# A change to a kernel

A Trainium2 kernel in raw Bass. Each change is traced through the code before it is run; then its result is given, and at the end why.

## The inputs

From the reference program:

~~~python
kernel_name = 'mk_adj_ffn_d2_adj_r2_ed9d74'
~~~

The reference program's inputs, by name, type and shape:

~~~text
x: float32 [16, 512, 128]
adj: float32 [16, 512, 512]
L0_gnn_W: float32 [128, 128]
L0_gnn_b: float32 [128]
L0_ffn_weight: float32 [128, 128]
L0_ffn_bias: float32 [128]
L1_gnn_w_se: float32 [3, 128]
L1_gnn_b_se: float32 [3]
L1_gnn_conv1_w: float32 [128, 128, 1]
L1_gnn_bn1_g: float32 [128]
L1_gnn_bn1_b: float32 [128]
L1_gnn_bn1_m: float32 [128]
L1_gnn_bn1_v: float32 [128]
L1_gnn_conv2_w: float32 [128, 128, 17]
L1_gnn_bn2_g: float32 [128]
L1_gnn_bn2_b: float32 [128]
L1_gnn_bn2_m: float32 [128]
L1_gnn_bn2_v: float32 [128]
L1_gnn_w_msg: float32 [128, 128]
L1_gnn_b_msg: float32 [128]
L1_gnn_w_ih: float32 [384, 256]
L1_gnn_b_ih: float32 [384]
L1_gnn_w_hh: float32 [384, 128]
L1_gnn_b_hh: float32 [384]
L1_ffn_ln_w: float32 [128]
L1_ffn_ln_b: float32 [128]
L1_ffn_W: float32 [128, 128]
L1_ffn_b: float32 [128]
~~~

## The kernel

This version passes the check below. Parts that the changes do not touch are left out, as marked.

~~~python
from contextlib import ExitStack
import concourse.bass as bass
from concourse import mybir
# ... lines 4 to 9 stand in the diff
P = 128
B, N, C = 16, 512, 128
NT = N // P
TAPS = 17
# ... lines 14 to 18 left out
ITERS = 30
STEP = 0.01
GT = 8
GROUPS = B * NT // GT
GN = GT * P
NSE = 3
# ... lines 25 to 38 stand in the diff
def settle(eng, passed):
    eng.sem_inc(passed, 1)
def tiles(ap):
    return ap.rearrange("p (t c) -> p t c", c=C)
def phases(ap):
    return ap.rearrange("p (m s) -> p s m", s=2)
def spread(col, n, width):
    return col.rearrange("p (t o) -> p t o", o=1).broadcast_to([P, n, width])
def build(nc, x, adj, w0, b0, wf, bf, w_se, b_se, conv1_w, bn1, conv2_w, bn2, w_msg, b_msg,
          w_ih, b_ih, w_hh, b_hh, ln_w, ln_b, w1, b1, out):
    with ExitStack() as ctx:
        def sb(name, shape, dt=F32):
            return ctx.enter_context(nc.sbuf_tensor(name, shape, dt))
        def sem(name):
            return ctx.enter_context(nc.semaphore(name))
# ... lines 54 to 67 stand in the diff
        def split(name, shape):
            return sba(name + "_h", shape, F32R), sba(name + "_l", shape, F32R)
        work = sba("work", [P, 20 * N])
        def piece(first, count):
            return work[:, first * N:(first + count) * N]
# ... lines 73 to 76 left out
        nat = tiles(work[:, 12 * N + C * TAPS:20 * N])
        N_W0, N_WF, N_W1, N_MSG, N_IH, N_HH, N_CONV1, N_SE = 0, 1, 2, 3, 4, 10, 13, 14
# ... lines 79 to 123 left out
        t_ring = [sb(f"t_ring{r}", [P, GN])[:] for r in range(2)]
        u_ring = [sb(f"u_ring{r}", [P, GN])[:] for r in range(2)]
        g_ring = [sb(f"g_ring{r}", [P, GN])[:] for r in range(4)]
        h_ring = [sb(f"h_ring{r}", [P, GN])[:] for r in range(4)]
        g_ring += [sb(f"g_ring{r}", [P, GN])[:] for r in range(4, GROUPS)]
        psum = ctx.enter_context(nc.psum_tensor("psum", [P, 8, N], F32))
# ... lines 130 to 136 stand in the diff
        s_const = sem("s_const")
        s_ident = sem("s_ident")
        s_fold = sem("s_fold")
# ... lines 140 to 143 left out
        s_wturn0 = sem("s_wturn0")
        s_wfull = sem("s_wfull")
        s_wturn = sem("s_wturn")
        s_whigh = sem("s_whigh")
        s_wlow = sem("s_wlow")
# ... lines 149 to 155 stand in the diff
        s_adjt_odd = sem("s_adjt_odd")
        s_deg = sem("s_deg")
        s_dinv = sem("s_dinv")
# ... lines 159 to 190 left out
        s_conv_pre = sem("s_conv_pre")
# ... lines 192 to 199 left out
        s_x_nmp_lo = sem("s_x_nmp_lo")
# ... lines 201 to 203 left out
        s_r = sem("s_r")
        s_z_ps = sem("s_z_ps")
        s_z = sem("s_z")
# ... lines 207 to 214 left out
        s_x3 = sem("s_x3")
        f_mm = sem("f_mm")
        f_tanh = sem("f_tanh")
        f_u = sem("f_u")
        f_silu = sem("f_silu")
# ... lines 220 to 228 stand in the diff
        f_half = sem("f_half")
        f_out_half = sem("f_out_half")
        s_store = sem("s_store")
# ... lines 232 to 257 left out
        FILLS = 8
        SUM_FILLS = 2
        sum_nat = [tiles(conv_pre[:]), tiles(n_act[:])]
        def embedding():
            at = 3 * C
# ... lines 263 to 277 left out
        def slots(eng, slot, first=EARLY, apart=1):
            for k in range(first, GROUPS):
                slot(0, k)
            for it in range(1, apart):
                for k in range(GROUPS):
                    slot(it, k)
            with eng.Fori(apart, ITERS) as it:
                for k in range(GROUPS):
                    slot(it, k)
            for k in range(GROUPS):
                slot(ITERS, k)
        def loaded(c, q):
            return (c + 2 - q) * 16
        def later(b):
# ... lines 292 to 301 stand in the diff
            if k >= lag:
                if isinstance(it, int) and it == ITERS:
                    return None
                return it, k - lag, it * GROUPS + (k - lag)
            if isinstance(it, int) and it == 0:
                return None
            return it - 1, k - lag + GROUPS, (it - 1) * GROUPS + (k - lag + GROUPS)
        @block.sync
        def _(sp):
# ... lines 311 to 318 left out
            for dst, src in ((nat[:, N_W0, :], w0), (nat[:, N_WF, :], wf),
                             (bcol[:, B0:B0 + 1], col(b0)), (bcol[:, BF:BF + 1], col(bf))):
                sp.dma_start(dst, src).then_inc(s_first, 16)
            for dst, src in weights:
                sp.dma_start(dst, src).then_inc(s_wload, 16)
            for row, v in ((lnw_row, ln_w), (lnb_row, ln_b), (bmsg_row, b_msg)):
                sp.dma_start(row[:], v.rearrange("(o c) -> o c", o=1).broadcast_to([P, C])).then_inc(s_small, 16)
# ... lines 326 to 332 left out
            for k in range(GROUPS - 1):
                sp.wait_ge(f_out, k + 1)
                sp.dma_start(out_dram[:, GT * k:GT * k + GT, :], y_all[:, GT * k:GT * k + GT, :]).then_inc(s_store, 16)
            for h in range(2):
                part = slice(B * NT - GT + NT * h, B * NT - GT + NT * h + NT)
                sp.wait_ge(f_out_half, h + 1)
                sp.dma_start(out_dram[:, part, :], y_all[:, part, :]).then_inc(s_store, 16)
            sp.wait_ge(s_store, 16 * (GROUPS + 1))
        @block.gpsimd
        def _(pool):
# ... lines 343 to 345 left out
            def vectors():
# ... lines 347 to 349 left out
                def link(ins):
                    count[0] += 1
                    ins.then_inc(s_chain, 1)
                    pool.wait_ge(s_chain, count[0])
# ... lines 354 to 358 left out
                pool.tensor_tensor(pair(SH1), pair(BE1), pair(U0), ALU.subtract)
                link(pool.tensor_tensor(pair(S0), pair(BR), pair(HR), ALU.add))
                pool.tensor_scalar(pair(RZB), pair(S0), 0.5, None, ALU.mult)
                pool.tensor_scalar(bcol[:, HNB:HNB + 1], bcol[:, HN:HN + 1], 0.5, None, ALU.mult).then_inc(s_vectors, 1)
            def rstd(w, n):
                pool.wait_ge(s_stat[w], n + 1)
                settle(pool, s_passed_pool)
                pool.tensor_scalar(ln_ve[:, w, :], ln_stat[:, w, :, 2], 1.0 / C, EPS, ALU.mult, ALU.add).then_inc(s_rs[w], 1)
                pool.wait_ge(s_rs[w], 2 * n + 1)
                pool.tensor_tensor(ln_rs[:, w, :], ln_ve[:, w, :], half_neg[:, 0:NT], ALU.pow).then_inc(s_rs[w], 1)
# ... lines 369 to 390 stand in the diff
                    pool.wait_ge(s_h1, 2 * b + 1)
                    if c is not None:
                        pool.wait_ge(s_xs, c + 1)
                    inner = slice(EDGE, EDGE + INNER)
                    odd = phases(h_full[:])[:, 1, inner]
                    for k in range(2):
                        even = phases(h_full[:, 2 * k:2 * k + 2 * (EDGE + INNER)])[:, 0, inner]
                        ins = pool.tensor_tensor(diff[:, k, inner], even, odd, ALU.subtract)
                    ins.then_inc(s_diff, 1)
                    pool.wait_ge(s_diff_hi, b + 1)
                    pool.tensor_tensor(diff_s[1][:, :, inner], diff[:, :, inner], diff_s[0][:, :, inner].bitcast(F32),
                                       ALU.subtract).then_inc(s_diff_lo, 1)
                    for w in range(2):
                        pool.wait_ge(s_emb_sg, 2 * b + w + 1)
                        pool.tensor_tensor(emb_f[w][0][:], emb_f[w][0][:], emb_f[w][1][:], ALU.mult).then_inc(s_emb_v, 1)
                if b is None and c is not None:
                    pool.wait_ge(s_wload, 16 * NWEIGHTS)
                    pool.wait_ge(s_xs, 1)
                    for k in range(SUM_FILLS):
                        even, odd = (conv2_nat[:, :, 8 * k + h:8 * k + h + 7:2].rearrange("p i t -> p t i") for h in range(2))
                        pool.tensor_tensor(sum_nat[k], even, odd, ALU.add).then_inc(s_sums, 1)
# ... lines 412 to 419 left out
                        pool.wait_ge(s_norm[1], c + 1)
                    edges(b, p, 0)
# ... lines 422 to 429 stand in the diff
                    rstd(2, c)
                if l1:
                    pool.wait_ge(s_x_conv, 2 * b + 2)
                    wait(pool, s_z_ps, b)
# ... lines 434 to 443 stand in the diff
                    pool.wait_ge(s_deg, 3 * d + 3)
                    wait(pool, s_x1, d)
                    pool.tensor_tensor(deg0[:, 2, :], deg0[:, 1, :], half_neg[:, 0:NT], ALU.pow).then_inc(s_dinv, 1)
                    pool.wait_ge(s_dinv, 2 * d + 1)
                    pool.tensor_tensor(dinv[:], deg0[:, 2, :], deg0[:, 0, :], ALU.mult).then_inc(s_dinv, 1)
            steps(pool, step)
            slots(pool, slot)
        @block.tensor
        def _(pe):
            def keep_awake(bk, count):
                for _ in range(count):
                    pe.matmul(bank[bk][:, 0:P], ident[:], ident[:], start=True, stop=True)
# ... lines 456 to 458 left out
            for j in range(2):
                m = pe.transpose(bank[CONV][:, C * j:C * j + C], nat[:, N_W0 + j, :], ident[:])
            m.then_inc(s_wturn0, 1)
            def spread_vectors():
                pe.wait_ge(s_folded1, 1)
                pe.matmul(bank[TURN_A][0:KB, 0:C], b1_cols, ident[:], start=True, stop=True)
                for j in range(8):
                    m = pe.matmul(bank[TURN_A][0:KD, 2 * (C + j):2 * (C + j) + 1],
                                  emb_row[:, j, :, :].rearrange("o q i -> o (q i)")[:, 0:KD],
                                  ident[0:1, 0:1], start=True, stop=True)
                m.then_inc(s_rows, 1)
# ... lines 470 to 480 stand in the diff
                            src = nat[:, k - TAPS + N_IH, :]
                        else:
                            src, rows = nat[0:NSE, N_SE, :], NSE
                        m = pe.transpose(bank[CONV + f % 4][:, C * i:C * i + rows], src, ident[0:rows, 0:rows])
                    m.then_inc(s_wturn, 1)
            def turn_sums():
                for k in range(SUM_FILLS):
                    pe.wait_ge(s_sums, k + 1)
                    if k == 0:
                        pe.wait_ge(s_wlow, FILLS - 1)
                    else:
                        pe.wait_ge(s_whigh, FILLS)
# ... lines 493 to 508 left out
            def tokens(dst, lhs, weight, done):
                for t in range(NT):
                    m = pe.matmul(dst[:, C * t:C * t + C], lhs[:, P * t:P * t + P], w_full[:, weight, :], start=True, stop=True)
                m.then_inc(done, 1)
# ... lines 513 to 523 left out
            def step(b, p, c, d):
# ... lines 525 to 672 left out
                if l1:
                    pe.wait_ge(s_x_nmp, b + 1)
                    pe.wait_ge(s_x_nmp_lo, b + 1)
# ... lines 676 to 680 left out
                    product(bank[TURN_A], w(IH + 4), x_c, stop=False)
                    product(bank[TURN_A], w(IH + 5), x_n, start=False).then_inc(s_gin_ps, 1)
# ... lines 683 to 727 stand in the diff
            act.wait_ge(s_wturn0, 1)
            act.activation(w_full[:, W0:W0 + 2, :], tiles(bank[CONV])[:, 0:2, :], ACT.Copy).then_inc(s_wfull, 1)
            def vec(c):
                return bcol[:, c:c + 1]
            def weights_high(first, last):
                for f in range(first, last):
                    act.wait_ge(s_wturn, f + 1)
                    n = min(4, NSPLIT - 4 * f)
                    ins = act.activation(wt[0][:, 4 * f:4 * f + n, :], tiles(bank[CONV + f % 4])[:, 0:n, :], ACT.Copy)
                    if f == FILLS - 2:
                        ins = act.activation(parts_se(0), embedding(), ACT.Copy)
                    ins.then_inc(s_whigh, 1)
                if last < FILLS - 1:
# ... lines 741 to 747 stand in the diff
                for k in range(SUM_FILLS):
                    act.wait_ge(s_wturn, FILLS + k + 1)
                    act.activation(wsum[0][:, 4 * k:4 * k + 4, :], tiles(bank[DIST_A + k]), ACT.Copy).then_inc(s_whigh, 1)
            def adjt_even(c, q, mt):
# ... lines 752 to 754 left out
                act.activation(adj_t[q][:, mt, :], bank[TURN_A], ACT.Copy).then_inc(s_adjt_even, 1)
# ... lines 756 to 759 left out
            def silu(j, s):
                act.wait_ge(f_u, s + 1)
                act.activation(g_ring[j], u_ring[j % 2], ACT.Silu).then_inc(f_silu, 1)
            def tanh(it, k):
                if isinstance(it, int) and it == 0:
                    act.wait_ge(s_norm[3], GT // NT * (k + 1))
                    src = y_all[:, GT * k:GT * k + GT, :].rearrange("p t c -> p (t c)")
                else:
                    act.wait_ge(f_mm, (it - 1) * GROUPS + k + 1)
# ... lines 769 to 795 stand in the diff
            def candidate(b):
                act.wait_ge(s_n_pre, b)
                wait(act, s_upd, b - 1)
                act.activation(n_act[:], n_pre, ACT.Tanh, bias=vec(BN_)).then_inc(s_n, 1)
            def step(b, p, c, d):
# ... lines 801 to 803 left out
                if l1:
                    act.wait_ge(s_conv1, b + 1)
                    wait(act, s_conv2, b)
                    act.activation(h_full[:, HALO:HALO + N], bank[CHAN], ACT.Relu, bias=vec(SH1), scale=vec(SC1)).then_inc(s_h1, 1)
                    act.activation(h_odd[0][:, EDGE + 1:EDGE + INNER], phases(bank[CHAN])[:, 1, :], ACT.Relu,
                                   bias=vec(SH1), scale=vec(SC1)).then_inc(s_h1, 1)
                    act.wait_ge(s_diff, b + 1)
                    act.activation(diff_s[0][:, :, EDGE:EDGE + INNER], diff[:, :, EDGE:EDGE + INNER], ACT.Copy).then_inc(s_diff_hi, 1)
                    act.wait_ge(s_emb, b + 1)
                    wait(act, s_emb_lo, b)
                    for m in range(2):
                        for k in range(2):
                            j = 4 * m + 2 * k
                            ins = act.activation(emb_f[m][k][:], bank[CHAN][0:KD, :], ACT.Identity,
                                                 bias=emb_vec[:, j + 1:j + 2], scale=emb_vec[:, j:j + 1])
                        ins.then_inc(s_emb_sg, 1)
                        if m == 0 and ends(b, B - 1):
                            candidate(b)
                if later(b) and not ends(b, B - 1):
                    candidate(b)
                if l0:
                    act.wait_ge(s_q, c + 1)
                    wait(act, s_ffn, c)
                    act.activation(xh_t[:], bank[TURN_B], ACT.Copy).then_inc(s_xt[0], 1)
# ... lines 828 to 839 stand in the diff
                        act.wait_ge(s_emb_v, 2 * b + m + 1)
                        act.activation(emb[:], emb_f[m][0][:], ACT.Copy).then_inc(s_emb_hi, 1)
# ... lines 842 to 844 left out
                    if ends(b, B - 1):
                        silu(0, 0)
                        silu(1, 1)
                    exp(b, 0)
                    exp(b, 1)
                if l0:
# ... lines 851 to 854 left out
                    act.activation(xh_t[:], bank[TURN_X], ACT.Copy, bias=1.0).then_inc(s_xt[1], 1)
# ... lines 856 to 862 left out
                if l1:
                    act.wait_ge(s_conv_pre, b + 1)
                    wait(act, s_z_ps, b)
                    act.activation(x_conv[0][:], conv_pre[:], ACT.Relu, bias=vec(SH2)).then_inc(s_x_conv, 1)
                    act.wait_ge(s_x_conv, 2 * b + 1)
                    act.activation(conv_pre[:], conv_pre[:], ACT.Relu, bias=vec(SH2)).then_inc(s_x_conv, 1)
# ... lines 869 to 904 left out
        def _(dve):
            count = [0]
            def link(ins):
                count[0] += 1
                ins.then_inc(s_fold, 1)
                dve.wait_ge(s_fold, count[0])
            def vec(c):
                return bcol[:, c:c + 1]
            dve.memset(half_neg[:], -0.5)
            dve.memset(f_stat[:], C * EPS)
            dve.memset(ident[:], 1.0).then_inc(s_const, 1)
# ... lines 916 to 924 left out
            for j, t, value in EMB_CONST:
                ins = dve.memset(emb_row[:, j, :, NSE * t:NSE * t + NSE], value)
            link(ins)
            dve.wait_ge(s_first, 16 * 4)
            first = nat[:, N_W0:N_W0 + 2, :]
            link(dve.tensor_reduce(bcol[:, T0:T0 + 2], first, AX_X, ALU.add))
            link(dve.tensor_tensor(bcol[:, U0:U0 + 2], bcol[:, B0:B0 + 2], bcol[:, T0:T0 + 2], ALU.subtract))
            link(dve.tensor_scalar(bcol[:, T0:T0 + 2], bcol[:, U0:U0 + 2], 1.0 / C, None, ALU.mult))
            dve.tensor_tensor(first, first, spread(bcol[:, T0:T0 + 2], 2, C), ALU.add).then_inc(s_folded0, 1)
            def fold():
                w1_nat = nat[:, N_W1, :]
                dve.wait_ge(s_small, 16 * NSMALL)
                dve.wait_ge(s_wload, 16 * NWEIGHTS)
                link(dve.tensor_tensor(tmp_w, w1_nat, lnb_row, ALU.mult))
                dve.tensor_tensor(w1_nat, w1_nat, lnw_row, ALU.mult)
                link(dve.tensor_reduce(vec(FB1), tmp_w, AX_X, ALU.add))
                link(dve.tensor_reduce(vec(B0), w1_nat, AX_X, ALU.add))
# ... lines 942 to 950 stand in the diff
                    ins = dve.tensor_scalar(emb_row[:, j, :, NSE * t:NSE * t + NSE],
                                            emb_bias.rearrange("o (q i) -> o q i", q=1).broadcast_to([1, 4, NSE]),
                                            scale, None, ALU.mult)
                ins.then_inc(s_folded1, 1)
            def weights_low(first, last):
                for f in range(first, last):
                    dve.wait_ge(s_whigh, f + 1)
                    n = min(4, NSPLIT - 4 * f)
                    ins = dve.tensor_tensor(wt[1][:, 4 * f:4 * f + n, :], tiles(bank[CONV + f % 4])[:, 0:n, :],
                                            wt[0][:, 4 * f:4 * f + n, :].bitcast(F32), ALU.subtract)
                    if f == FILLS - 2:
                        ins = dve.tensor_tensor(parts_se(1), embedding(), parts_se(0).bitcast(F32), ALU.subtract)
                    ins.then_inc(s_wlow, 1)
            def sums_low():
                for k in range(SUM_FILLS):
                    dve.wait_ge(s_whigh, FILLS + k + 1)
                    dve.tensor_tensor(wsum[1][:, 4 * k:4 * k + 4, :], tiles(bank[DIST_A + k]),
                                      wsum[0][:, 4 * k:4 * k + 4, :].bitcast(F32), ALU.subtract).then_inc(s_wlow, 1)
# ... lines 969 to 972 left out
            def ready():
                dve.wait_ge(s_whigh, FILLS)
                dve.wait_ge(s_wlow, FILLS - 1)
# ... lines 976 to 989 left out
            def stats(w, n):
                settle(dve, s_passed_dve)
                for t in range(0, NT, 2):
                    ins = dve.bn_stats(ln_stat[:, w, t:t + 2, :].rearrange("p t v -> p (t v)"),
                                       x_tok[:, bass.ds(n * NT + t, 2), :].rearrange("p t c -> p c t"))
                ins.then_inc(s_stat[w], 1)
            def degree_sums(d, p):
                dve.wait_ge(s_in[p], loaded(d, p))
                wait(dve, s_dinv, 2 * d)
                dve.tensor_reduce(deg[:], adj_in[p], AX_X, ALU.add).then_inc(s_deg, 1)
# ... lines 1000 to 1002 left out
            def degree_parts(d):
                dve.wait_ge(s_deg, 3 * d + 1)
                dve.tensor_scalar(deg0[:, 0, :], deg[:], 0.0, None, ALU.not_equal).then_inc(s_deg, 1)
                dve.scalar_tensor_tensor(out=deg0[:, 1, :], in0=deg[:], scalar=0.0, in1=deg[:],
                                         op0=ALU.is_equal, op1=ALU.add).then_inc(s_deg, 1)
            def norm(w, n):
# ... lines 1009 to 1016 left out
                for t in range(NT):
                    dst = xh[:, t:t + 1, :] if w < 3 else y_all[:, bass.ds(n * NT + t, 1), :]
                    ins = dve.tensor_scalar(dst, x_tok[:, bass.ds(n * NT + t, 1), :], ln_stat[:, w, t, 1:2],
                                            ln_rs[:, w, t:t + 1], ALU.subtract, ALU.mult)
                ins.then_inc(s_norm[w], 1)
            def adjt_odd(c, q, mt):
                dve.wait_ge(s_adj_turned, 4 * c + mt + 1)
                wait(dve, s_edge_p, 2 * (c - 1))
                dve.tensor_copy(adj_t[q][:, mt, :], bank[TURN_B]).then_inc(s_adjt_odd, 1)
# ... lines 1026 to 1047 stand in the diff
                dve.wait_ge(f_tanh, s + 1)
                wait(dve, f_silu, s - 1)
                if isinstance(it, int) and it == 0:
                    src = y_all[:, group, :].rearrange("p t c -> p (t c)")
                else:
                    src = y_ps[k % 2].rearrange("p h n -> p (h n)")
                dve.scalar_tensor_tensor(out=u_ring[k % 2], in0=t_ring[k % 2], scalar=STEP, in1=src,
                                         op0=ALU.mult, op1=ALU.add).then_inc(f_u, 1)
            def last_half(h):
                part = slice(B * NT - GT + NT * h, B * NT - GT + NT * h + NT)
                dve.tensor_tensor(y_all[:, part, :], x_tok[:, part, :],
                                  y_ps[(GROUPS - 1) % 2][:, h, :].rearrange("p (t c) -> p t c", c=C), ALU.add).then_inc(f_out_half, 1)
            def residual(k):
                group = slice(GT * k, GT * k + GT)
                if k == GROUPS - 1:
                    dve.wait_ge(f_half, 1)
                    last_half(0)
                    dve.wait_ge(f_mm, ITERS * GROUPS)
                    last_half(1)
                    return
# ... lines 1068 to 1092 stand in the diff
                dve.scalar_tensor_tensor(out=phases(conv_pre[:]), in0=bank[CONV].rearrange("p (s m) -> p s m", s=2),
                                         scalar=vec(SC2), in1=phases(conv_pre[:]), op0=ALU.mult,
                                         op1=ALU.add).then_inc(s_conv_pre, 1)
            def step(b, p, c, d):
# ... lines 1097 to 1099 left out
                if l0:
# ... lines 1101 to 1103 left out
                    dve.scalar_tensor_tensor(out=xs[:], in0=xh[:], scalar=1.0, in1=spread(dinv[:], NT, C),
                                             op0=ALU.add, op1=ALU.mult).then_inc(s_xs, 1)
# ... lines 1106 to 1111 left out
                if l1:
# ... lines 1113 to 1115 left out
                    dve.tensor_tensor(h_odd[1][:, inner], phases(h_full[:])[:, 1, inner], h_odd[0][:, inner].bitcast(F32),
                                      ALU.subtract).then_inc(s_h1_lo, 1)
                if l1:
                    dve.wait_ge(s_msg, b + 1)
                    wait(dve, s_nmp, b)
                    dve.tensor_tensor(msg_tok[:], tiles(bank[TOK]),
                                      bmsg_row[:].rearrange("p (o c) -> p o c", o=1).broadcast_to([P, NT, C]),
                                      ALU.add).then_inc(s_msg_pre, 1)
                if isinstance(b, int) and b == 0:
                    split_bias()
                if later(b):
                    dve.wait_ge(s_r, b)
                    dve.wait_ge(s_gh_n, b)
                    wait(dve, s_n, b - 1)
                    dve.scalar_tensor_tensor(out=n_pre, in0=gate_r, scalar=1.0, in1=gh_n,
                                             op0=ALU.add, op1=ALU.mult).then_inc(s_rh, 1)
                    dve.wait_ge(s_rh, b)
                    dve.wait_ge(s_gin_ps, b)
                    dve.tensor_tensor(n_pre, n_pre, bank[TURN_A], ALU.add).then_inc(s_n_pre, 1)
                    if ends(b, B):
                        norm(3, B - 2)
                    dve.wait_ge(s_n, b)
                    wait(dve, s_back, b - 1)
                    dve.tensor_tensor(upd[:], xc[q][:], n_act[:], ALU.subtract).then_inc(s_x_less_n, 1)
                    dve.wait_ge(s_x_less_n, b)
                    dve.wait_ge(s_z, b)
                    dve.scalar_tensor_tensor(out=upd[:], in0=gate_z, scalar=1.0, in1=upd[:],
                                             op0=ALU.add, op1=ALU.mult).then_inc(s_z_part, 1)
                    dve.wait_ge(s_z_part, b)
# ... lines 1145 to 1155 stand in the diff
                    wait(dve, s_x_conv_lo, b)
                    dve.scalar_tensor_tensor(out=phases(conv_pre[:]),
                                             in0=bank[TURN_X][:, 0:N // 2].rearrange("p (s m) -> p s m", s=1).broadcast_to([P, 2, N // 2]),
                                             scalar=vec(SC2), in1=phases(xc[p][:]), op0=ALU.mult,
                                             op1=ALU.add).then_inc(s_common_read, 1)
                if l0:
                    dve.wait_ge(s_agg, c + 1)
                    dve.tensor_tensor(agg_tok[:], tiles(bank[TOK]), spread(dinv[:], NT, C), ALU.mult).then_inc(s_agg_scaled, 1)
                    dve.wait_ge(s_agg_scaled, c + 1)
                    dve.scalar_tensor_tensor(out=x_graph(c), in0=agg_tok[:], scalar=0.0, in1=x_graph(c),
                                             op0=ALU.max, op1=ALU.add).then_inc(s_x1, 1)
# ... lines 1167 to 1170 left out
                if l1:
                    dve.wait_ge(s_emb_hi, 2 * b + 2)
                    for m, emb, first, last in ((0, emb_m, 2, 4), (1, emb_n, 1, 2), (1, emb_n, 3, 4)):
                        rows = slice(QUAD * first, min(QUAD * last, KD))
                        ins = dve.tensor_tensor(emb[rows, :], emb_f[m][0][rows, :], emb[rows, :].bitcast(F32), ALU.subtract)
                    ins.then_inc(s_emb_lo, 1)
                if later(b):
                    dve.wait_ge(s_back, b)
                    dve.tensor_tensor(x_graph(b - 1), x_graph(b - 1), tiles(bank[TURN_X]), ALU.add).then_inc(s_x3, 1)
# ... lines 1180 to 1186 left out
                if ends(b, B - 1):
                    dve.wait_ge(s_x3, b)
# ... lines 1189 to 1193 left out
                if later(b) and not ends(b, B - 1):
                    dve.wait_ge(s_x3, b)
# ... lines 1196 to 1198 left out
                if l0:
                    dve.wait_ge(s_ffn, c + 1)
                    dve.tensor_tensor(x_graph(c), x_graph(c), tiles(bank[TOK]), ALU.add).then_inc(s_x2, 1)
# ... lines 1202 to 1205 left out
                if l1 and not ends(b, B - 1):
                    conv_sum(b)
                if ends(b, B - 1):
# ... lines 1209 to 1223 stand in the diff
                    weights_low(6, 7)
                if d is not None:
                    adjt_odd(d, p, 3)
# ... lines 1227 to 1230 left out
                if l1:
                    dve.wait_ge(s_x_nmp, b + 1)
                    wait(dve, s_z_ps, b)
                    dve.tensor_tensor(x_nmp[1][:], bank[CHAN], x_nmp[0][:].bitcast(F32), ALU.subtract).then_inc(s_x_nmp_lo, 1)
                if ends(b, B - 2):
# ... lines 1236 to 1243 stand in the diff
                    dve.wait_ge(s_xt[2], c + 1)
                    dve.tensor_tensor(xc_s[1][:], xc[q][:], xc_s[0][:].bitcast(F32), ALU.subtract).then_inc(s_xl, 1)
                if d is not None:
# ... lines 1247 to 1251 left out
            slots(dve, slot)
# ... lines 1253 to 1277 left out
~~~

## The check

Each version is built for the chip and then run in the instruction-level simulator with its race detector on. The run must end, and the outputs must be finite and agree with the reference within bounds. A version can fail by a data race, a semaphore race, a deadlock, NaN or inf, wrong values, a read of memory that it has not written, or a refusal by the build. The simulator fills memory that was never written with NaN and refuses most reads of bytes that still belong to an earlier tile. The race detector takes semaphore waits and drains, with what follows from them, as order. Queue order serves between TensorE's matmuls and transposes, except in the row-tile case below; on another engine it does not order a compute instruction's write after an earlier compute instruction's read, whatever the distance. It also counts as data races, when nothing orders them, two engines on one PSUM bank and 32-partition quadrant, reads included; two matmuls from different row tiles of one tiling mode into one bank and quadrant; and two Pool instructions in which different Q7 cores both read or both write the same 16 partitions, the cores being counted from each operand's start partition. A wait on an engine's compute instruction covers its earlier compute instructions. Most reads of SBUF or PSUM bytes last written under another tensor's name are refused, padding included.

## Change 1, to the kernel above

~~~diff
--- before.py
+++ after.py
@@ -4,6 +4,7 @@
 F32 = mybir.dt.float32
 BF16 = mybir.dt.bfloat16
 F32R = mybir.dt.float32r
+I32 = mybir.dt.int32
 ALU = mybir.AluOpType
 ACT = mybir.ActivationFunctionType
 AX_X = mybir.AxisListType.X
@@ -25,14 +26,20 @@
 QUAD = 32
 KD = 3 * QUAD + 3 * NSE
 KB = 2 * QUAD + 1
-LAG_S = 2
-LAG_V = 3
-LAG_P = 4
-LAG_A = 5
+LAG_S = 1
+LAG_P = 5
 LAG_T = 6
-ACT_TILES = (1, 1, 1, 1, 1, 1, 1, 1)
-DVE_TILES = (2, 2, 2, 2, 2, 2, 2, 2)
+PAIR = 2 * GT
+LAG_ROOT = 3
+BY_POWER = 4
+LINKS = 7
 EARLY = 7
+SEED_SLOPE = -0.5
+SEED = 1593424000.0 - 2.0 ** 31
+SHARE_2 = 0.5 ** (1.0 / 3.0)
+SHARE_1 = (SHARE_2 / 2.0) ** (1.0 / 3.0)
+SHARE_0 = (SHARE_1 / 2.0) ** (1.0 / 3.0)
+LESS = [3.0 * share * share for share in (SHARE_0, SHARE_1, SHARE_2)]
 def wait(eng, sem, count):
     if not isinstance(count, int) or count > 0:
         eng.wait_ge(sem, count)
@@ -54,14 +61,14 @@
         x_tok = sb("x_tok", [P, B * NT, C])
         y_all = sb("y_all", [P, B * NT, C])
         w1_t = sb("w1_t", [P, C])
-        w1c_t = sb("w1c_t", [P, C])
         ident = sb("ident", [P, P])
         ones_bf = sb("ones_bf", [KB, P], BF16)
         bias1 = sb("bias1", [KB, NT, C], BF16)
         half_neg = sb("half_neg", [P, 8])
         f_stat = sb("f_stat", [P, 4, 2, GT, 3])
-        f_var = sb("f_var", [P, 2, GT])
-        f_rs = sb("f_rs", [P, 4, GT])
+        f_var = sb("f_var", [P, BY_POWER, GT])
+        f_rs = sb("f_rs", [P, 2, PAIR])
+        f_share = sb("f_share", [P, PAIR])
         phase_a = ctx.enter_context(ExitStack())
         def sba(name, shape, dt=F32):
             return phase_a.enter_context(nc.sbuf_tensor(name, shape, dt))
@@ -130,7 +137,10 @@
         bank = [psum[:, i, :] for i in range(8)]
         TURN_A, TURN_B, TURN_X, TOK, CONV, CHAN, DIST_A, DIST_B = range(8)
         y_ps = [psum[:, 2 * r:2 * r + 2, :] for r in range(2)]
-        g_ps = [psum[:, 4 + 2 * r:6 + 2 * r, :] for r in range(2)]
+        g_ps = [psum[:, 4 + r:6 + r, :] for r in range(2)]
+        root = psum[:, 7, 0:5 * PAIR].rearrange("p (w t) -> p w t", t=PAIR)
+        VAR = 2
+        GUESS = [(1, 3), (0, 4)]
         s_first = sem("s_first")
         s_small = sem("s_small")
         s_wload = sem("s_wload")
@@ -149,7 +159,6 @@
         s_rows = sem("s_rows")
         s_rows_read = sem("s_rows_read")
         s_ready = sem("s_ready")
-        s_ones = sem("s_ones")
         s_in = [sem(f"s_in{p}") for p in range(2)]
         s_adj_turned = sem("s_adj_turned")
         s_adjt_even = sem("s_adjt_even")
@@ -220,9 +229,9 @@
         f_bn = sem("f_bn")
         f_v = sem("f_v")
         f_pow = sem("f_pow")
+        f_link = sem("f_link")
+        f_root = sem("f_root")
         f_norm = sem("f_norm")
-        f_norm_act = sem("f_norm_act")
-        f_norm_dve = sem("f_norm_dve")
         f_turn = sem("f_turn")
         f_state = sem("f_state")
         f_out = sem("f_out")
@@ -292,10 +301,10 @@
             return b is not None and not (isinstance(b, int) and b == 0)
         def exists(b):
             return b is not None and not (isinstance(b, int) and b == B)
-        def dve_norms(it, j):
-            return it * sum(n > 0 for n in DVE_TILES) + sum(n > 0 for n in DVE_TILES[:j])
-        def act_norms(it, j):
-            return it * sum(ACT_TILES) + sum(ACT_TILES[:j])
+        def both(j):
+            return j // 2 % 2
+        def pairs(i, j):
+            return i * (GROUPS // 2) + j // 2 - BY_POWER // 2
         def ends(b, last):
             return isinstance(b, int) and b == last
         def earlier(it, k, lag):
@@ -369,22 +378,24 @@
             def edges(b, p, mt):
                 pool.wait_ge(s_exp, 4 * b + mt + 1)
                 pool.tensor_tensor(edge[:, mt, :], edge[:, mt, :], adj_t[p][:, mt, :], ALU.mult).then_inc(s_edge_p, 1)
-            def power(i, j, s):
-                pool.wait_ge(f_v, s + 1)
-                wait(pool, f_norm_act, act_norms(i, j + 1) - sum(ACT_TILES) // 2)
-                pool.tensor_tensor(f_rs[:, j % 4, :], f_var[:, j % 2, :], half_neg[:, 0:GT], ALU.pow).then_inc(f_pow, 1)
-            def scale(j, s):
-                pool.wait_ge(f_pow, s + 1)
+            def power(j):
+                pool.wait_ge(f_v, j + 1)
+                half = slice(GT * (j % 2), GT * (j % 2) + GT)
+                pool.tensor_tensor(f_rs[:, both(j), half], f_var[:, j, :], half_neg[:, 0:GT], ALU.pow).then_inc(f_pow, 1)
+            def scale(i, j, s):
+                if isinstance(i, int) and i == 0 and j < BY_POWER:
+                    pool.wait_ge(f_pow, j + 1)
+                else:
+                    pool.wait_ge(f_root, pairs(i, j) + 1)
                 wait(pool, f_turn, s - 3)
-                t = GT - ACT_TILES[j] - DVE_TILES[j]
-                pool.tensor_tensor(tiles(h_ring[j % 4])[:, 0:t, :], tiles(g_ring[j])[:, 0:t, :],
-                                   spread(f_rs[:, j % 4, 0:t], t, C), ALU.mult).then_inc(f_norm, 1)
+                for h in (j % 2, 1 - j % 2):
+                    at = GT * (j % 2) + NT * h
+                    pool.tensor_tensor(tiles(h_ring[j % 4])[:, NT * h:NT * h + NT, :], tiles(g_ring[j])[:, NT * h:NT * h + NT, :],
+                                       spread(f_rs[:, both(j), at:at + NT], NT, C), ALU.mult).then_inc(f_norm, 1)
             def slot(it, k):
                 before = earlier(it, k, LAG_P)
                 if before is not None:
-                    i, j, s = before
-                    power(i, j, s)
-                    scale(j, s)
+                    scale(*before)
             def step(b, p, c, d):
                 l1 = exists(b)
                 if l1:
@@ -422,8 +433,8 @@
                 if later(b) and not ends(b, B - 1):
                     rstd(3, b - 1)
                 if ends(b, B):
-                    power(0, 2, 2)
-                    scale(2, 2)
+                    power(2)
+                    power(3)
                 if l1:
                     edges(b, p, 2)
                 if c is not None:
@@ -434,10 +445,10 @@
                     pool.tensor_tensor(x_conv[1][:], conv_pre[:], x_conv[0][:].bitcast(F32), ALU.subtract).then_inc(s_x_conv_lo, 1)
                 if ends(b, B - 1):
                     rstd(3, b - 1)
-                    power(0, 0, 0)
-                    scale(0, 0)
-                    power(0, 1, 1)
-                    scale(1, 1)
+                    power(0)
+                    scale(0, 0, 0)
+                    power(1)
+                    scale(0, 1, 1)
                 if d is not None:
                     if b is not None:
                         rstd(0, d)
@@ -470,11 +481,11 @@
             def turn_weights(first, last):
                 for f in range(first, last):
                     wait(pe, s_wlow, f - 3)
-                    for i in range(4 if f < FILLS - 1 else 3):
+                    for i in range(4 if f < FILLS - 1 else 2):
                         k = 4 * f + i
                         rows = P
                         if f == FILLS - 1:
-                            src = nat[:, (N_W1, N_MSG, N_W0)[i], :]
+                            src = nat[:, (N_W1, N_MSG)[i], :]
                         elif k < TAPS:
                             src = conv2_nat[:, :, k]
                         elif k < NSPLIT:
@@ -683,45 +694,57 @@
                 if l1:
                     product(bank[DIST_B], w(IH + 3), x_n, start=False).then_inc(s_z_ps, 1)
             steps(pe, step)
+            def product_group(it, k):
+                s = (it - 1) * GROUPS + k
+                pe.wait_ge(f_state, s + 1)
+                for h in range(2):
+                    for t in range(NT):
+                        m = pe.matmul(y_ps[k % 2][:, h, C * t:C * t + C], y_all[:, GT * k + NT * h + t, :], w1_t[:],
+                                      start=False, stop=True, skip_group_check=True)
+                    if h == 0 and ends(it, ITERS) and k == GROUPS - 1:
+                        m.then_inc(f_half, 1)
+                m.then_inc(f_mm, 1)
+            def bias_free(it, k):
+                if ends(it, 0) or (ends(it, 1) and k == 0):
+                    pe.wait_ge(s_x3, B)
+                elif ends(it, ITERS) and k > 0:
+                    pe.wait_ge(f_out, k)
+                else:
+                    pe.wait_ge(f_u, it * GROUPS + k)
+            def bias(k, part):
+                h, c = part // 2, part % 2
+                pe.matmul(y_ps[(k + 1) % 2][:, h, 2 * C * c:2 * C * c + 2 * C], ones_bf[:],
+                          bias1[:, 0:2, :].rearrange("p t c -> p (t c)"),
+                          start=(c == 0), stop=False, skip_group_check=True)
             def slot(it, k):
-                if not (isinstance(it, int) and it == 0):
-                    s = (it - 1) * GROUPS + k
-                    pe.wait_ge(f_state, s + 1)
-                    if ends(it, 1) and k < 2:
-                        pe.wait_ge(s_x3, B)
-                    elif isinstance(it, int) and it == ITERS:
-                        if k >= 2:
-                            pe.wait_ge(f_out, k - 1)
-                        else:
-                            pe.wait_ge(f_u, ITERS * GROUPS - 1 + k)
-                    else:
-                        pe.wait_ge(f_u, s + GROUPS - 1)
-                    centred = GT - DVE_TILES[k]
-                    for h in range(2):
-                        biased = min(NT, centred - NT * h)
-                        pe.matmul(y_ps[k % 2][:, h, 0:C * biased], ones_bf[:],
-                                  bias1[:, 0:biased, :].rearrange("p t c -> p (t c)"),
-                                  start=True, stop=False, skip_group_check=True)
-                        for t in range(NT):
-                            m = pe.matmul(y_ps[k % 2][:, h, C * t:C * t + C], y_all[:, GT * k + NT * h + t, :],
-                                          w1_t[:] if t < biased else w1c_t[:], start=False, stop=True, skip_group_check=True)
-                        if h == 0 and ends(it, ITERS) and k == GROUPS - 1:
-                            m.then_inc(f_half, 1)
-                    m.then_inc(f_mm, 1)
+                if not ends(it, 0):
+                    product_group(it, k)
                 before = earlier(it, k, LAG_T)
+                ahead = not (ends(it, 0) and k < GROUPS - 1) and not (ends(it, ITERS) and k == GROUPS - 1)
                 if before is not None:
                     i, j, s = before
-                    pe.wait_ge(f_norm, s + 1)
-                    if ACT_TILES[j]:
-                        pe.wait_ge(f_norm_act, act_norms(i, j + 1))
-                    pe.wait_ge(f_norm_dve, dve_norms(i, j) + 1)
-                    wait(pe, f_state, s - 1)
-                    for t in range(GT):
-                        rows = P if t < GT - DVE_TILES[j] else P - 1
-                        m = pe.transpose(g_ps[j % 2][0:rows, t // NT, P * (t % NT):P * (t % NT) + P],
-                                         tiles(h_ring[j % 4])[:, t, 0:rows], ident[:])
+                    pe.wait_ge(f_norm, 2 * s + 1)
+                    if ends(i, 0) and j < 2:
+                        pe.wait_ge(*((s_conv_pre, B) if j == 0 else (s_r, B)))
+                    else:
+                        pe.wait_ge(f_state, s - 1)
+                for n in range(GT):
+                    if before is not None:
+                        if n == NT:
+                            pe.wait_ge(f_norm, 2 * s + 2)
+                            if ends(i, 0) and j == 0:
+                                pe.wait_ge(s_x_nmp_lo, B)
+                            else:
+                                pe.wait_ge(f_state, s)
+                        t = (n + NT * (j % 2)) % GT
+                        m = pe.transpose(g_ps[j % 2][:, t // NT, P * (t % NT):P * (t % NT) + P],
+                                         tiles(h_ring[j % 4])[:, t, :], ident[:])
+                    if ahead and n % 2 == 0:
+                        if n == 0:
+                            bias_free(it, k)
+                        bias(k, n // 2)
+                if before is not None:
                     m.then_inc(f_turn, 1)
-            pe.wait_ge(s_ones, 1)
             slots(pe, slot, LAG_T, 2)
         @block.scalar
         def _(act):
@@ -741,7 +764,6 @@
                     return
                 act.wait_ge(s_wturn, FILLS)
                 act.activation(w1_t[:], bank[CONV + (FILLS - 1) % 4][:, 0:C], ACT.Copy)
-                act.activation(w1c_t[:], bank[CONV + (FILLS - 1) % 4][:, 2 * C:3 * C], ACT.Copy)
                 act.activation(w_full[:, MSG, :], bank[CONV + (FILLS - 1) % 4][:, C:2 * C], ACT.Copy).then_inc(s_whigh, 1)
                 act.wait_ge(s_vectors, 1)
             def sums_high():
@@ -769,27 +791,16 @@
                     src = y_ps[k % 2].rearrange("p h n -> p (h n)")
                 wait(act, f_u, it * GROUPS + k - 1)
                 act.activation(t_ring[k % 2], src, ACT.Tanh).then_inc(f_tanh, 1)
-            def scale(j, s):
-                act.wait_ge(f_pow, s + 1)
-                wait(act, f_turn, s - 3)
-                first = GT - ACT_TILES[j] - DVE_TILES[j]
-                for t in range(first, first + ACT_TILES[j]):
-                    ins = act.activation(tiles(h_ring[j % 4])[:, t, :], tiles(g_ring[j])[:, t, :], ACT.Copy,
-                                         scale=f_rs[:, j % 4, t:t + 1])
-                ins.then_inc(f_norm_act, 1)
             def state(j, s):
                 act.wait_ge(f_turn, s + 1)
                 act.activation(y_all[:, GT * j:GT * j + GT, :].rearrange("p t c -> p (t c)"),
                                g_ps[j % 2].rearrange("p h n -> p (h n)"), ACT.Copy).then_inc(f_state, 1)
             def slot(it, k):
+                if not ends(it, ITERS):
+                    tanh(it, k)
                 before = earlier(it, k, LAG_S)
                 if before is not None:
                     silu(*before[1:])
-                if not (isinstance(it, int) and it == ITERS):
-                    tanh(it, k)
-                before = earlier(it, k, LAG_A)
-                if before is not None:
-                    scale(*before[1:])
                 before = earlier(it, k, LAG_T)
                 if before is not None:
                     state(*before[1:])
@@ -828,12 +839,11 @@
                 if ends(b, B):
                     tanh(0, 4)
                     silu(3, 3)
-                    scale(0, 0)
                     tanh(0, 5)
                     state(0, 0)
                     silu(4, 4)
-                    scale(1, 1)
                     tanh(0, 6)
+                    silu(5, 5)
                 if l1:
                     wait(act, s_dist, 4 * b)
                     for m, emb in enumerate((emb_m, emb_n)):
@@ -942,9 +952,6 @@
                 dve.tensor_tensor(vec(FB1), vec(FB1), vec(B1), ALU.add)
                 link(dve.tensor_scalar(vec(BF), vec(B0), -1.0 / C, None, ALU.mult))
                 link(dve.tensor_scalar(w1_nat, w1_nat, vec(BF), float(C) ** 0.5, ALU.add, ALU.mult))
-                dve.wait_ge(s_wturn0, 1)
-                link(dve.tensor_scalar(nat[:, N_W0, :], w1_nat, w1_nat[:, C - 1:C], None, ALU.subtract))
-                dve.tensor_copy(nat[:, N_W0, C - 1:C], vec(FB1))
                 for r in range(3):
                     dve.tensor_copy(b1_cols[:, 32 * r:32 * r + 1], vec(FB1))
                 for j, t, scale in EMB_BIAS:
@@ -1026,22 +1033,16 @@
             def edges(b, p, mt):
                 dve.wait_ge(s_exp, 4 * b + mt + 1)
                 dve.tensor_tensor(edge[:, mt, :], edge[:, mt, :], adj_t[p][:, mt, :], ALU.mult).then_inc(s_edge_v, 1)
-            def scale(j, s):
-                dve.wait_ge(f_pow, s + 1)
-                wait(dve, f_turn, s - 3)
-                for t in range(GT - DVE_TILES[j], GT):
-                    ins = dve.tensor_scalar(tiles(h_ring[j % 4])[:, t, :], tiles(g_ring[j])[:, t, :],
-                                            f_stat[:, j % 4, 0, t, 1:2], f_rs[:, j % 4, t:t + 1],
-                                            ALU.subtract, ALU.mult)
-                ins.then_inc(f_norm_dve, 1)
+            def statistics_of(j, s, q):
+                if q == 0:
+                    dve.wait_ge(f_silu, s + 1)
+                two = g_ring[j][:, 2 * C * q:2 * C * q + 2 * C].rearrange("p (o c) -> p c o", o=2)
+                ins = dve.bn_stats(f_stat[:, j % 4, 0, 2 * q:2 * q + 2, :].rearrange("p t w -> p (t w)"), two)
+                if q == GT // 2 - 1:
+                    ins.then_inc(f_bn, 1)
             def statistics(j, s):
-                dve.wait_ge(f_silu, s + 1)
-                wait(dve, f_v, s - 3)
-                wait(dve, f_norm_dve, s - 3)
                 for q in range(GT // 2):
-                    both = g_ring[j][:, 2 * C * q:2 * C * q + 2 * C].rearrange("p (o c) -> p c o", o=2)
-                    ins = dve.bn_stats(f_stat[:, j % 4, 0, 2 * q:2 * q + 2, :].rearrange("p t w -> p (t w)"), both)
-                ins.then_inc(f_bn, 1)
+                    statistics_of(j, s, q)
             def scaled_sum(it, k):
                 group = slice(GT * k, GT * k + GT)
                 s = it * GROUPS + k
@@ -1068,25 +1069,64 @@
                 dve.wait_ge(f_mm, (ITERS - 1) * GROUPS + k + 1)
                 dve.tensor_tensor(y_all[:, group, :], x_tok[:, group, :],
                                   y_ps[k % 2].rearrange("p h (t c) -> p (h t) c", c=C), ALU.add).then_inc(f_out, 1)
-            def variance(j, s):
-                dve.wait_ge(f_bn, s + 1)
-                wait(dve, f_pow, s - 1)
+            def variance(j):
+                dve.wait_ge(f_bn, j + 1)
                 squares = f_stat[:, j % 4, :, :, 2].rearrange("p o t -> p t o")
-                dve.tensor_reduce(f_var[:, j % 2, :], squares, AX_X, ALU.add).then_inc(f_v, 1)
+                dve.tensor_reduce(f_var[:, j, :], squares, AX_X, ALU.add).then_inc(f_v, 1)
+            def twice(v):
+                return v.rearrange("p (w t) -> p w t", w=1).broadcast_to([P, 2, PAIR])
+            def guess(n):
+                return root[:, GUESS[n][0]:GUESS[n][1] + 1:GUESS[n][1] - GUESS[n][0], :]
+            def share(n, done):
+                rows = root[:, GUESS[n][0]:GUESS[n][1] + 1:VAR - GUESS[n][0], :].rearrange("p w t -> p t w")
+                dve.wait_ge(f_link, done)
+                dve.tensor_reduce(f_share[:], rows, AX_X, ALU.mult).then_inc(f_link, 1)
+            def better(n, less, done):
+                dve.wait_ge(f_link, done)
+                dve.scalar_tensor_tensor(out=guess(1 - n), in0=twice(f_share[:]), scalar=less,
+                                         in1=twice(root[:, GUESS[n][0], :]), op0=ALU.subtract, op1=ALU.mult).then_inc(f_link, 1)
+            def root_link(n, i, j, s):
+                done = LINKS * pairs(i, j) + n
+                if n == 0:
+                    dve.wait_ge(f_bn, s + 2)
+                    if ends(i, 0) and j == BY_POWER:
+                        dve.wait_ge(s_z, B)
+                    squares = f_stat[:, j % 4:j % 4 + 2, :, :, 2].rearrange("p g o t -> p g t o")
+                    dve.tensor_reduce(root[:, VAR, :].rearrange("p (g t) -> p g t", t=GT), squares, AX_X, ALU.add).then_inc(f_link, 1)
+                elif n == 1:
+                    dve.wait_ge(f_link, done)
+                    dve.tensor_scalar(guess(0).bitcast(I32), twice(root[:, VAR, :]).bitcast(I32), SEED_SLOPE, SEED,
+                                      ALU.mult, ALU.add).then_inc(f_link, 1)
+                elif n == 2:
+                    share(0, done)
+                elif n == 3:
+                    better(0, LESS[0], done)
+                elif n == 4:
+                    share(1, done)
+                elif n == 5:
+                    better(1, LESS[1], done)
+                elif n == 6:
+                    share(0, done)
+                else:
+                    dve.wait_ge(f_link, done)
+                    dve.wait_ge(f_norm, 2 * s - 4)
+                    dve.scalar_tensor_tensor(out=f_rs[:, both(j), :], in0=f_share[:], scalar=LESS[2],
+                                             in1=root[:, GUESS[0][0], :], op0=ALU.subtract, op1=ALU.mult).then_inc(f_root, 1)
             def slot(it, k):
-                before = earlier(it, k, LAG_A)
-                if before is not None:
-                    scale(*before[1:])
-                before = earlier(it, k, LAG_S)
-                if before is not None:
-                    statistics(*before[1:])
-                if isinstance(it, int) and it == ITERS:
+                if ends(it, ITERS):
                     residual(k)
                 else:
                     scaled_sum(it, k)
-                before = earlier(it, k, LAG_V)
-                if before is not None:
-                    variance(*before[1:])
+                older = earlier(it, k, LAG_ROOT + (k + 1) % 2)
+                first, last = (0, 5) if k % 2 else (5, LINKS + 1)
+                if older is not None and first < last:
+                    root_link(first, *older)
+                before = earlier(it, k, LAG_S)
+                for q in range(GT // 2):
+                    if before is not None:
+                        statistics_of(*before[1:], q)
+                    if older is not None and first + 1 + q < last:
+                        root_link(first + 1 + q, *older)
             def conv_sum(b):
                 dve.wait_ge(s_conv2, b + 1)
                 dve.wait_ge(s_common_read, b + 1)
@@ -1145,11 +1185,6 @@
                     dve.scalar_tensor_tensor(out=upd[:], in0=upd[:], scalar=0.5, in1=n_act[:],
                                              op0=ALU.mult, op1=ALU.add).then_inc(s_upd, 1)
                 if ends(b, B):
-                    for r in range(2):
-                        ins = dve.memset(g_ps[r][3 * QUAD:P, 1, C * (NT - DVE_TILES[r]):], 1.0)
-                    ins.then_inc(s_ones, 1)
-                    scale(0, 0)
-                    scale(1, 1)
                     scaled_sum(0, 4)
                 if l1:
                     dve.wait_ge(s_common, b + 1)
@@ -1209,15 +1244,16 @@
                     statistics(1, 1)
                     scaled_sum(0, 2)
                 if ends(b, B):
-                    variance(2, 2)
+                    variance(2)
                     statistics(3, 3)
                 if later(b) and not ends(b, B - 1):
                     norm(3, b - 1)
                 if ends(b, B):
                     scaled_sum(0, 5)
-                    variance(3, 3)
+                    variance(3)
                     statistics(4, 4)
                     scaled_sum(0, 6)
+                    statistics(5, 5)
                 if l0 and b is None:
                     weights_low(4, 6)
                     norm(2, c)
@@ -1236,8 +1272,8 @@
                     scaled_sum(0, 0)
                     scaled_sum(0, 1)
                 if ends(b, B - 1):
-                    variance(0, 0)
-                    variance(1, 1)
+                    variance(0)
+                    variance(1)
                     scaled_sum(0, 3)
                     statistics(2, 2)
                 if l0:
~~~

### Trace

**Step 1: the diff in order.**
- Constants: I32 added; LAG_S=1, LAG_P=5, LAG_ROOT=3, BY_POWER=4, LINKS=7, PAIR=16; seed and LESS values. ACT_TILES, DVE_TILES, LAG_A, LAG_V go.
- SBUF: `w1c_t` goes, `f_var` [P,4,8], `f_rs` [P,2,16], `f_share` [P,16] new. A net shrink.
- PSUM: `g_ps[0]` is banks 4,5, `g_ps[1]` is 5,6; `root` takes 80 columns of bank 7.
- Semaphores: `s_ones`, `f_norm_act`, `f_norm_dve` go; `f_link`, `f_root` come.
- Pool: `power(j)` only for groups 0..3; `scale` in two halves, two `f_norm` increments.
- PE: weight fill 7 turns two matrices; bias matmuls move one slot ahead; transposes by halves.
- ACT: its scale goes, tanh precedes silu, `silu(5, 5)` in the tail.
- DVE: its scale goes; Newton root in 8 links; three lines of `fold`, the `s_ones` memset and the `f_v`/`f_pow` waits go.

**Step 2: shared bank 5.** GROUPS = 64/8 = 8, so j and s have one parity. For even s, n=0..3 write bank 4 after `f_state >= s-1` (state s-2 read it), n=4..7 write bank 5 after `f_state >= s`. For odd s, t=(n+4)%8 starts with half 1, bank 6, while state s-1 may read 4,5; then bank 5 after `f_state >= s`. Pool's `for h in (j % 2, 1 - j % 2)` gives the same half order, and PE waits 2s+1 and 2s+2. Sound.

**Step 3: first use of banks 4 to 7.** Group 0 waits `s_conv_pre` B for bank 4 and `s_x_nmp_lo` B for bank 5; group 1 waits `s_r` B for bank 6, then `f_state` 1. Bank 7 is first written by link 0 after `dve.wait_ge(s_z, B)`, reached with i an int 0 and j=4 in slot(0,7). Whether a left-out line has a later `keep_awake` on bank 7 is not visible.

**Step 4: bias ahead.** Slot (it,k) fills `y_ps[(k+1)%2]`, last read by tanh and scaled_sum of (it,k-1), whose `f_u` is it*8+k. That is the wait. At slot(0,7) and (1,0) it is `s_x3` B, after DVE's TURN_A and TURN_X reads. At ITERS, k=6 waits `f_out` 6, i.e. residual(5), the last reader of `y_ps[1]`; k=0 waits `f_u` 240. Part c=0 has start=True, which clears the bank's bits; part c=1 then overwrites its clear columns, and products accumulate. That matches the Trainium skill's PSUM page on `first_mm`. Banks 0..3 are untouched by the interleaved transposes.

**Step 5: root arithmetic and operands.** guess(0) is rows 1,3, guess(1) rows 0,4; share(0) multiplies rows 1,2,3, share(1) rows 0,2,4: v·y². With y = a·r, (v·y²−3a²)·y has scale −2a³. S2=0.794, S1=0.735, S0=0.716; 2·S2³=1. The seed minus 2^31 sets the sign bit, so signs run −,+,−,+: the final is positive. 1597463007 + 2^23·log2(0.716) is about 1593.42M, which agrees. The int result is near −1.1e9, inside int32; fp32 rounding costs about 1e-5 relative and Newton removes it. Each instruction has at most one PSUM tensor input and 4-byte outputs, legal by the PSUM page. The mean is dropped, but `w1_nat` is centred.

**Step 6: link counts.** slot(0,7): root of (0,4), links 0..4; `f_bn` 6 needs `statistics(5, 5)`, now in the tail. slot(1,0): lag 4 again gives (0,4), links 5,6,7. pairs(0,4)=0, pairs(0,6)=1, pairs(1,0)=2. Last: slot(30,2) finishes (29,6); total 118, and scale(29,7) waits 116+3−2+1=118. Final link waits `f_norm` 2s−4, scales through s−3, the last users of that `f_rs` row. The next pair's link 0 waits `f_bn` s+2, incremented at q=3 after link 7, so it covers the readers of VAR and `f_share`.

**Step 7: removed waits in statistics.** `f_stat[j%4]` is rewritten without `f_v`. Is DVE's write after its own read ordered? Statistics(s) waits `f_silu` s+1, silu waited `f_u` s+1, and that scaled_sum covers every earlier DVE instruction. Link 0 on the pair with s−4 ran in slot s−1 or s−2. For groups 4..7 the variance calls precede the matching scaled_sum. Closed.

**Step 8: rings and deadlock.** u_ring: `f_silu` s−1 means silu(s−2) done, which ACT issues in slot s−1. t_ring: `f_u` s−1. h_ring: `f_turn` s−3. PE slot s needs state(s−7) from ACT slot s−1, which needs PE slot s−1's turn; its bias needs `f_u` s−1. No cycle.

**Step 9: Pool scale at the loop entry.** Pool runs `slots(pool, slot)` with apart=1: slot(0,7) traced with ints, then `eng.Fori(1, 30)`. slot(0,7) gives scale(0,2,2), waiting `f_pow` 3. In the loop at k=0, `earlier` returns (it-1, 3, (it-1)*8+3). Here i is a loop expression, so `isinstance(i, int) and i == 0 and j < BY_POWER` is false and the else branch is taken: `pool.wait_ge(f_root, pairs(i, j) + 1)` = (it−1)·4+1−2+1, which is 0 at it=1. The wait passes at once. The `f_turn` wait is also 0.

This scale reads `f_rs[:, 1, 8:16]`, written by `power(3)`. Does anything else order them? `power(3)` raises `f_pow` to 4, but the only waits are `f_pow` 1, 2 (step B−1) and 3. The only Pool work between them is scale(0,2,2)'s two multiplies, whose `f_norm` Pool never waits on. `variance` no longer waits on `f_pow`, and no other engine's signal returns to Pool in between. So the read after write within Pool rests on queue position only.

**Step 10: does queue position suffice?** The check counts waits and drains as order and grants queue order to TensorE alone. On silicon one core serves the same 16 partitions of both, so the value would probably be right; the detector judges order. j=3 is the only case: k=1..4 give j=4..7 with real `f_root` values. `g_ring[3]` itself is covered by `f_v` 4.

**Step 11: weighing.** Numbers, banks, counts and deadlock all close. One access lacks an order: the Pool read of `f_rs` for group 3 at it=1. It stands on every schedule, so a data race is the forecast; the doubt is whether the detector counts a same-queue read after a write separated by two instructions.

Verdict before the run: it fails with a data race (chance of passing: 38 in 100).

### Result

The version failed with a data race.

~~~text
RaceCondition: Single-core race (core 0)
READ(f_rs) without proper synchronization with prior op WRITE(f_rs) which is Pool instruction #312, but this READ is only synchronized with Pool instructions through #311.
Prior Instruction I-524 :  PL TensorTensor wait:S[f_v]>=4 out=[dt.float32@f_rs_set+24:[[32, 128], [1, 8]]] in=[dt.float32@f_var_set+24:[[32, 128], [1, 8]], dt.float32@half_neg_set:[[8, 128], [1, 8]]] op=AluOpType.pow  update:S[f_pow]++1
Current Instruction I-541 :  PL TensorTensor wait:S[f_turn]>=R[Pool_tmp_538] out=[dt.float32@h_ring3_set+512:[[1024, 128], [1, 512]]] in=[dt.float32@g_ring3_set+512:[[1024, 128], [1, 512]], dt.float32@f_rs_set+28:[[32, 128], [1, 4], [0, 128]]] op=AluOpType.mult  update:S[f_norm]++1
~~~

## Trying a fix

Step 9 found this fault. Pool #312, I-524, is `power(3)` writing `f_rs_set+24`; I-541 is the h=1 half of group 3's scale, reading from `+28`. Coverage through #311 is `power(2)`, from `f_pow` 3. A wait for `f_pow` 4 before Pool's slots supplies the missing order.

~~~diff
--- before.py
+++ after.py
@@ -459,4 +459,5 @@
                     pool.tensor_tensor(dinv[:], deg0[:, 2, :], deg0[:, 0, :], ALU.mult).then_inc(s_dinv, 1)
             steps(pool, step)
+            pool.wait_ge(f_pow, 4)
             slots(pool, slot)
         @block.tensor
~~~

Only `power(0)` to `power(3)` raise `f_pow`, and all four are issued before the new wait, so it can be met and covers #312 for both halves of the scale. Later groups wait on real `f_root` counts. No memory or semaphore is added. The remaining risk is a fault that the first race hid, in the left-out lines, the shared bank 5 or the root's numbers. Chance of passing: 83 in 100.

The patched version passed the check.

The pass confirms that the missing order between `power(3)` and group 3's scale was the fault the check found. It shows no chip behaviour, as the patched version was not run on one. The patch cures the fault: Pool waits on the true producer, and the change stays whole. The wait also holds back group 2's scale, which needs only `f_pow` 3; a wait placed inside group 3's scale at it=1 would not.

## Why change 1 failed

The rule, from the check's text and the message: on Pool, queue position does not order a read after a write; a semaphore wait or a drain, or what follows from them, must. In the passing kernel every Pool `scale` waited for `f_pow` at s+1, the count of its own `power`.

On a chip harm is unclear. Both operands start at partition 0, so each Q7 core reads what it wrote itself; the Trainium skill's GPSIMD page warns of stale reads where a different core wrote. Not run.

The trace in hindsight. Step 9 decided it, and step 10's count of the affected groups holds: k=1..4 at it=1 give j=4..7 with real `f_root` counts.

The doubt in step 11, whether a write with two instructions between still counts, is settled by the message: it does. The patched version adds one wait and passes, so the check found nothing else in banks, Newton root, link counts or removed waits.

Where step 8 writes `f_u` s−1 for the bias, the count waited for is s, as in step 4: the increment of the scaled sum of slot s−1. That makes no cycle either.

Step 3 left open what left-out lines do with bank 7. Step 10's remark on silicon stays a guess.

To carry over. When a wait is chosen by an `isinstance(i, int)` test and lags reach back from a hardware loop, run the loop's first trip by hand: check that each lagged group from the unrolled prologue still meets its producer's semaphore, and that no computed count falls to 0 where a producer still has to be waited for.
